# A change to a kernel

A Trainium2 kernel in raw Bass. Each change is traced through the code before it is run; then its result is given, and at the end why.

## The inputs

The reference program's inputs, by name, type and shape:

~~~text
L0_attn_inputs: float32 [2, 2048, 1024]
L0_attn_conv_w: float32 [3, 1024, 768]
L0_attn_conv_b: float32 [768]
L0_attn_wq: float32 [256, 16, 64]
L0_attn_bq: float32 [16, 64]
L0_attn_wk: float32 [256, 16, 64]
L0_attn_bk: float32 [16, 64]
L0_attn_wv: float32 [256, 16, 64]
L0_attn_bv: float32 [16, 64]
L0_attn_wo: float32 [16, 64, 256]
L0_attn_bo: float32 [256]
L0_attn_proj_w: float32 [256, 1024]
L0_attn_proj_b: float32 [1024]
L0_ffn_W_base: float32 [1024, 1024]
L0_ffn_b_base: float32 [1024]
L0_ffn_W_gate: float32 [8, 1024]
L0_ffn_W_thr: float32 [1, 1024]
L0_ffn_b_thr: float32 [1]
L0_ffn_A: float32 [8, 16, 1024]
L0_ffn_B: float32 [8, 1024, 16]
~~~

## The kernel

This version passes the check below. Parts that the changes do not touch are left out, as marked.

~~~python
from contextlib import ExitStack
import numpy as np
import concourse.bass as bass
from concourse import mybir
F32 = mybir.dt.float32
F32R = mybir.dt.float32r
ALU = mybir.AluOpType
ACT = mybir.ActivationFunctionType
AX_X = mybir.AxisListType.X
P = 128
BATCH, SEQ, DM = 2, 2048, 1024
TOK = BATCH * SEQ
STAGES = 3
TAPS = 3
WB = 256
HEADS, DH = 16, 64
# ... lines 17 to 19 left out
ST = 512
NST = TOK // ST
ST_SEQ = SEQ // ST
BLK = ST // P
NBLK = TOK // P
CC = DM // P
CF = 3 * WB // P
KC = WB // P
HP = HEADS // 2
WIN = ST + TAPS - 1
XS = 4
# ... lines 31 to 39 left out
EPS = 1e-5
# ... lines 41 to 44 left out
HI, LO = 0, 1
PASSES = ((HI, HI), (HI, LO), (LO, HI))
class AttentionStart:
# ... lines 48 to 50 left out
    def __init__(self, ctx, nc):
        def sb(name, shape, dt):
            return ctx.enter_context(nc.sbuf_tensor(name, shape, dt))
        def sem(name):
            return ctx.enter_context(nc.semaphore(name))
        NW, TILE = self.NW, CF * ST
        self.arena = sb("weights", [P, ARENA], F32R)
# ... lines 58 to 62 left out
        self.ident = sb("identity", [P, P], F32)
        self.bq, self.bk = sb("q_bias", [P, HP], F32), sb("k_bias", [P, HP], F32)
        self.bv, self.bo = sb("v_bias_rows", [P, HE], F32), sb("o_bias", [P, KC], F32)
# ... lines 66 to 71 left out
        self.w_hi, self.w_lo = sem("attn_w_hi"), sem("attn_w_lo")
# ... lines 73 to 76 left out
def conv_phase(nc, xT, conv_w, conv_b, convT, attn, attn_w, q_bias, k_bias, v_bias, o_bias):
    COLS = SF * P
    PAIRS = ST // 2
    LAST_UNIT = UNITS - 1
    with ExitStack() as ctx:
        def sb(name, shape, dt):
            return ctx.enter_context(nc.sbuf_tensor(name, shape, dt))
        def sem(name):
            return ctx.enter_context(nc.semaphore(name))
# ... lines 86 to 102 left out
        w_hi, w_lo = sem("conv_w_hi"), sem("conv_w_lo")
# ... lines 104 to 108 left out
        out_ready = sem("conv_out_ready")
# ... lines 110 to 124 left out
        def _(sp):
            def unit(t, sweep, u):
                for c in range(CC):
# ... lines 128 to 130 left out
                    if sweep is not None:
                        n = CC * sweep + c
                        if n >= 2:
                            sp.wait_ge(w_lo, 2 * (n - 1))
# ... lines 135 to 137 left out
            def store(u):
                sp.wait_ge(out_ready, SF * u + SF)
                sp.dma_start(convT[u], out[:]).then_inc(stored, 16)
            sp.dma_start(bias[:], conv_b).then_inc(bias_loaded, 16)
            for sweep in range(SWEEPS):
# ... lines 143 to 145 left out
                if sweep == SWEEPS - 1:
                    sp.dma_start(attn.stage, attn_w[attn.WV]).then_inc(attn.stage_loaded, 16)
                    sp.wait_ge(w_lo, 2 * SWEEPS * CC)
# ... lines 149 to 152 left out
                    for b, src in ((attn.bq, q_bias), (attn.bk, k_bias), (attn.bv, v_bias.partition_broadcast(P)),
                                   (attn.bo, o_bias)):
                        sp.dma_start(b[:], src).then_inc(attn.bias_loaded, 16)
                unit(NST - 1, None, NST * sweep + NST - 1)
            for n, before in ((attn.WK, attn.WV), (attn.WO, attn.WK)):
                sp.wait_ge(attn.w_lo, before + 1)
# ... lines 159 to 161 left out
        def _(pool):
            nc.gpsimd.memset(attn.mask[:], 0.0).then_inc(attn.zeroed, 1)
            nc.gpsimd.memset(attn.ident[:], 0.0).then_inc(attn.zeroed, 1)
            for n in range(SWEEPS * CC):
# ... lines 166 to 169 left out
                nc.gpsimd.tensor_tensor(wsum[:], raw[:, 0, :], raw[:, 2, :], ALU.add).then_inc(w_sum, 1)
                pool.wait_ge(w_sum, n + 1)
                if n > 1:
                    pool.wait_ge(w_lo, 2 * (n - 1))
                nc.gpsimd.tensor_tensor(mix[:, 0, :], wsum[:], raw[:, 1, :], ALU.add).then_inc(w_mix, 1)
                nc.gpsimd.tensor_tensor(mix[:, 1, :], wsum[:], raw[:, 1, :], ALU.subtract).then_inc(w_mix, 1)
            pool.wait_ge(attn.zeroed, 2)
            nc.gpsimd.affine_select(out=attn.mask[:], in_=attn.mask[:], compare_op=ALU.is_ge, fill=MASKED, base=0,
                                    pattern=[[-1, P]], channel_multiplier=1).then_inc(attn.masks, 1)
            nc.gpsimd.affine_select(out=attn.ident[:], in_=attn.ident[:], compare_op=ALU.not_equal, fill=1.0, base=0,
                                    pattern=[[-1, P]], channel_multiplier=1).then_inc(attn.masks, 1)
        @block.scalar
        def _(act):
            def split_weights(n, c, i):
                if n >= CC:
                    wait_used(act, NST - 1, c)
                if i == 0:
                    act.wait_ge(w_loaded[n % 2], 16 * (n // 2 + 1))
                    nc.scalar.activation(w[:, c, HI, 0:2, :], wraw[:, n % 2, 0:TAPS:2, :], ACT.Copy).then_inc(w_hi, 1)
                else:
                    act.wait_ge(w_mix, 2 * n + 2)
                    nc.scalar.activation(w[:, c, HI, 2:4, :], wmix[:, n % 2, :, :], ACT.Copy, scale=0.5).then_inc(w_hi, 1)
# ... lines 192 to 224 left out
            def split_attn(n, raw, loaded, count):
                act.wait_ge(loaded, count)
                wait_free(act, attn.start[n], attn.start[n] + 2 * attn.NW)
                nc.scalar.activation(attn.w[n][:, HI, :], raw, ACT.Copy).then_inc(attn.w_hi, 1)
# ... lines 229 to 236 left out
        def _(dve):
            def mix(u, c):
                even, odd, src = xraw[:, c % XS, 0, :], xraw[:, c % XS, 1, :], xraw[:, c % XS, :, :]
                dst = xmix[:, c % 2, :, :]
# ... lines 241 to 245 left out
                nc.vector.tensor_tensor(dst[:, 3, :], even[:, 1:PAIRS + 1], odd[:, 0:PAIRS],
                                        ALU.subtract).then_inc(x_mix, 1)
            def split_x(u, c):
                dve.wait_ge(x_hi, CC * u + c + 1)
                nc.vector.tensor_tensor(xs[:, c % XS, LO, :, :], xmix[:, c % 2, :, :],
                                        xs[:, c % XS, HI, :, :].bitcast(F32), ALU.subtract).then_inc(x_lo, 1)
            def split_weights(n, c):
                dve.wait_ge(w_hi, 2 * n + 1)
                nc.vector.tensor_tensor(w[:, c, LO, 0:2, :], wraw[:, n % 2, 0:TAPS:2, :],
                                        w[:, c, HI, 0:2, :].bitcast(F32), ALU.subtract).then_inc(w_lo, 1)
                dve.wait_ge(w_hi, 2 * n + 2)
                nc.vector.scalar_tensor_tensor(out=w[:, c, LO, 2:4, :], in0=wmix[:, n % 2, :, :], scalar=0.5,
                                               in1=w[:, c, HI, 2:4, :].bitcast(F32), op0=ALU.mult,
                                               op1=ALU.subtract).then_inc(w_lo, 1)
            def finish(u):
                if not (isinstance(u, int) and u == 0):
                    dve.wait_ge(stored, 16 * u)
                for f in range(SF):
                    count = SF * u + f + 1
                    dve.wait_ge(mid_ready, 2 * count)
                    nc.vector.tensor_tensor(midmix[:, f, 0, :], mid[:, f, 0, :], mid[:, f, 1, :],
                                            ALU.add).then_inc(mid_mixed, 1)
                    nc.vector.tensor_tensor(midmix[:, f, 1, :], mid[:, f, 0, :], mid[:, f, 1, :],
                                            ALU.subtract).then_inc(mid_mixed, 1)
                    dve.wait_ge(mid_mixed, 2 * count)
                    nc.vector.tensor_tensor(out[:, f, 0:ST:2], midmix[:, f, 0, :], acc[f][0][:, 0, :], ALU.add)
                    nc.vector.tensor_tensor(out[:, f, 1:ST:2], midmix[:, f, 1, :], acc[f][0][:, 1, :],
                                            ALU.subtract).then_inc(out_ready, 1)
            def unit(u, sweep, last=False):
                for c in range(CC):
# ... lines 276 to 294 left out
                    if c == CC - 1:
                        split_attn(attn.WQ, wq_raw)
                        split_attn(attn.WK, attn.stage)
                        for n, (a, b) in enumerate((attn.V, attn.K, attn.Q)):
                            dve.wait_ge(attn.c_hi, n + 1)
                            nc.vector.tensor_tensor(attn.cs[:, LO, a:b, :], attn.craw[:, a:b, :],
                                                    attn.cs[:, HI, a:b, :].bitcast(F32), ALU.subtract).then_inc(attn.c_lo, 1)
            def split_attn(n, raw):
                dve.wait_ge(attn.w_hi, n + 1)
                nc.vector.tensor_tensor(attn.w[n][:, LO, :], raw, attn.w[n][:, HI, :].bitcast(F32),
                                        ALU.subtract).then_inc(attn.w_lo, 1)
# ... lines 306 to 314 left out
        def _(pe):
# ... lines 316 to 324 left out
            def unit(u, sweep):
                for c in range(CC):
                    if sweep is not None:
                        pe.wait_ge(w_lo, 2 * (CC * sweep + c) + 1)
                    pe.wait_ge(x_lo, CC * u + c + 1)
                    for f in range(SF):
                        if c == 0 and not (isinstance(u, int) and u == 0):
# ... lines 332 to 334 left out
                            pe.wait_ge(out_ready, SF * (u - 1) + f + 1)
                        last = products(u, c, f, (0, 1) if c == 0 or sweep is not None else range(PROD))
                    if sweep is not None:
                        pe.wait_ge(w_lo, 2 * (CC * sweep + c) + 2)
# ... lines 339 to 346 left out
class FfnStart:
    LATE = 2
    def __init__(self, ctx, nc, attn, proj_w, ffn_w, lora_b):
        def sb(name, shape, dt):
            return ctx.enter_context(nc.sbuf_tensor(name, shape, dt))
        def sem(name):
            return ctx.enter_context(nc.semaphore(name))
# ... lines 354 to 360 left out
        self.wp = [parts(attn.start[attn.WV] + 2 * DM * k, DM) for k in range(KC)]
        self.wf = [parts(wq + 2 * WCOLS * k, WCOLS) for k in range(kept)]
        self.wf += [pair[:, 2 * WCOLS * k:2 * WCOLS * (k + 1)].rearrange("p (i n) -> p i n", i=2) for k in range(self.LATE)]
        self.wb = parts(attn.start[attn.WO] + 2 * attn.NW, DM)
        wo = attn.start[attn.WO]
        self.x1T = attn.arena[:, wo:wo + 4 * DM].rearrange("p (i h k n) -> p i h k n", i=2, h=2, k=CC)
# ... lines 367 to 369 left out
        p = [(proj_w[k], self.wp[k], DM) for k in range(KC)]
        self.weights = [(lora_b, self.wb, DM)] + p + f
        self.AFTER_V, self.AFTER_QK = 1, 1 + KC
        self.KEPT = len(self.weights) - self.LATE
        raw = attn.craw[:].rearrange("p f n -> p (f n)")
        self.xt = raw[:, 0:2 * DM].rearrange("p (i n) -> p i n", i=2)
        self.yr = raw[:, 2 * DM:2 * DM + 2 * KC * P].rearrange("p (i k n) -> p i k n", i=2, k=KC)
# ... lines 377 to 389 stand in the diff
        def sb(name, shape, dt):
            return ctx.enter_context(nc.sbuf_tensor(name, shape, dt))
        def psum(name):
            return ctx.enter_context(nc.psum_tensor(name, [P, ST], F32))
        def sem(name):
            return ctx.enter_context(nc.semaphore(name))
        w, cs, craw = attn.w, attn.cs, attn.craw
        mask, ident = attn.mask, attn.ident
        bq, bk, bv, bo = attn.bq, attn.bk, attn.bv, attn.bo
        v = sb("v_heads", [P, BLK, HE], F32)
        q, k = ffn.q, ffn.k
        probs = sb("scores_and_probs", [P, 2, 2 * BLK, P], F32)
# ... lines 402 to 410 left out
        ps_o, ps_v = psum("ps_heads_out"), psum("ps_v")
# ... lines 412 to 418 left out
        w_hi, w_lo = attn.w_hi, attn.w_lo
        c_loaded, c_hi, c_lo = attn.c_loaded, attn.c_hi, attn.c_lo
        v_done, v_ready = sem("v_done"), sem("v_ready")
        k_zeroed = sem("k_zeroed")
# ... lines 423 to 436 left out
        def pair(t, s):
            return HP * t + s
        def exists(t, s):
            return not isinstance(t, int) or 0 <= pair(t, s) < PAIRS
        def tiles(eng, tile):
            tile(0)
            with eng.Fori(1, NST - 1) as t:
                tile(t)
            tile(NST - 1)
# ... lines 446 to 452 stand in the diff
        @block.sync
        def _(sp):
            def load_conv(t):
                sp.wait_ge(c_lo, 3 * t)
                for sweep in range(2):
                    part = slice(sweep * CF // 2, (sweep + 1) * CF // 2)
                    sp.dma_start(craw[:, part, :], convT[t + sweep * NST]).then_inc(c_loaded, 16)
            def store(t):
                sp.wait_ge(y_ready, KC * t + KC)
                sp.dma_start(yT[t], y).then_inc(stored, 16)
# ... lines 463 to 469 left out
            for i in range(2):
                sp.dma_start(ffn.yr[:, i, :, :], y_blocks[i]).then_inc(ffn.y_loaded[i], 16)
                sp.dma_start(ffn.xt[:, i, :], x[i]).then_inc(ffn.x_loaded[i], 16)
            sp.dma_start(ffn.pb[:], proj_b.partition_broadcast(P)).then_inc(ffn.pb_loaded, 16)
            for n, (src, _, cols) in enumerate(ffn.weights):
# ... lines 475 to 485 stand in the diff
            pool.wait_ge(k_zeroed, 4)
            pool.wait_ge(w_hi, attn.WO + 1)
            nc.gpsimd.tensor_tensor(w[attn.WO][:, LO, :], attn.stage, w[attn.WO][:, HI, :].bitcast(F32),
                                    ALU.subtract).then_inc(w_lo, 1)
            with pool.Fori(1, NST) as t:
                for n, (a, b) in ((0, V), (2, Q)):
                    pool.wait_ge(c_hi, 3 * t + n + 1)
                    pool.wait_ge(c_lo, 3 * t + n)
                    nc.gpsimd.tensor_tensor(cs[:, LO, a:b, :], craw[:, a:b, :], cs[:, HI, a:b, :].bitcast(F32),
                                            ALU.subtract).then_inc(c_lo, 1)
            pool.wait_ge(ffn.pb_loaded, 16)
            for i in range(2):
                pool.wait_ge(ffn.x_loaded[i], 16)
                nc.gpsimd.tensor_tensor(ffn.xt[:, i, :], ffn.xt[:, i, :], ffn.pb[:], ALU.add).then_inc(ffn.xb_ready, 1)
            for n in range(1, ffn.KEPT):
# ... lines 501 to 510 stand in the diff
                for a, b in parts:
                    nc.scalar.activation(cs[:, HI, a:b, :], craw[:, a:b, :], ACT.Copy).then_inc(c_hi, 1)
# ... lines 513 to 521 left out
            def exp(g, s):
                for h in range(2):
                    act.wait_ge(ntop_ready, 2 * g + h + 1)
                    for i in range(h * BLK, (h + 1) * BLK):
                        last = nc.scalar.activation(probs[:, s % 2, i, :], probs[:, s % 2, i, :], ACT.Exp,
# ... lines 527 to 535 left out
            def out(t):
                act.wait_ge(stored, 16 * (UNITS + t))
                for m in range(KC):
                    act.wait_ge(y_done, KC * t + m + 1)
                    nc.scalar.activation(y[:, m, :], ps_y[m][:], ACT.Identity, bias=bo[:, m:m + 1]).then_inc(y_ready, 1)
            def split_ffn(n):
                _, dst, cols = ffn.weights[n]
                act.wait_ge(ffn.w_loaded[n % STAGES], 16 * (n // STAGES + 1))
                if n >= ffn.AFTER_V:
                    act.wait_ge(v_done, PAIRS)
                if n >= ffn.AFTER_QK:
                    act.wait_ge(qk_done, 2 * PAIRS)
                nc.scalar.activation(dst[:, HI, :], ffn.stage[n % STAGES][:, 0:cols], ACT.Copy,
                                     scale=SCALING if n == 0 else 1.0).then_inc(ffn.w_hi, 1)
            def split_y():
                for i in range(2):
                    act.wait_ge(ffn.y_loaded[i], 16)
                    nc.scalar.activation(ffn.ys[:, i, HI, :, :], ffn.yr[:, i, :, :], ACT.Copy).then_inc(ffn.y_hi, 1)
            def tile(t):
                for s in range(HP):
# ... lines 556 to 564 left out
                    if s == QK_SPLIT and exists(t, HP):
                        act.wait_ge(qk_done, 2 * pair(t, HP))
# ... lines 567 to 582 left out
            nc.scalar.activation(w[attn.WO][:, HI, :], attn.stage, ACT.Copy).then_inc(w_hi, 1)
# ... lines 584 to 590 left out
        def _(dve):
            def split_k(t):
# ... lines 593 to 595 left out
                nc.vector.tensor_tensor(cs[:, LO, a:b, :], craw[:, a:b, :], cs[:, HI, a:b, :].bitcast(F32),
                                        ALU.subtract).then_inc(c_lo, 1)
            def v_out(n, b, cols):
                dve.wait_ge(v_done, n + 1)
                nc.vector.tensor_tensor(v[:, b, cols], ps_v[:], bv[:, cols], ALU.add).then_inc(v_ready, 1)
            def qk_out(g, s):
# ... lines 602 to 609 left out
                nc.vector.scalar_tensor_tensor(out=q[:, s % 2, LO, :], in0=ps_qt[:], scalar=bq[:, s:s + 1],
                                               in1=q[:, s % 2, HI, :].bitcast(F32), op0=ALU.add,
                                               op1=ALU.subtract).then_inc(q_ready, 1)
            def mask_max(g, s):
                for h in range(2):
                    dve.wait_ge(s_done, 2 * g + h + 1)
                    dve.sem_inc(scores_seen, 1)
# ... lines 617 to 624 left out
                    nc.vector.tensor_scalar(ntop[:, s % 2, half], top[:, s % 2, half], -SCORE_SCALE, None,
                                            ALU.mult).then_inc(ntop_ready, 1)
            def normalize(g, s):
# ... lines 628 to 630 left out
                nc.vector.tensor_tensor(probs[:, s % 2, :, :], probs[:, s % 2, :, :],
                                        inv[:, s % 2, :].unsqueeze(2).broadcast_to([P, 2 * BLK, P]),
                                        ALU.mult).then_inc(normed, 1)
# ... lines 634 to 636 left out
            def heads_out(g, s):
                dve.wait_ge(o_hi, g + 1)
                nc.vector.tensor_tensor(oT[:, s % 2, LO, :], ps_o[:], oT[:, s % 2, HI, :].bitcast(F32),
                                        ALU.subtract).then_inc(o_lo, 1)
# ... lines 641 to 654 stand in the diff
                    nc.vector.tensor_tensor(ffn.ys[:, i, LO, :, :], ffn.yr[:, i, :, :],
                                            ffn.ys[:, i, HI, :, :].bitcast(F32), ALU.subtract).then_inc(ffn.y_lo, 1)
            def tile(t):
                for s in range(HP):
                    normalize(pair(t, s), s)
                    if exists(t, s + 2):
                        qk_out(pair(t, s + 2), (s + 2) % HP)
                    if exists(t, s + 1):
                        mask_max(pair(t, s + 1), s + 1)
                    if s == QK_SPLIT and exists(t, HP):
                        split_k(t + 1)
                    probsT_out(pair(t, s))
                    if s < BLK or exists(t, HP):
                        v_out(*v_group(t, s))
                    if exists(t, s - 1):
                        heads_out(pair(t, s - 1), s - 1)
# ... lines 671 to 678 stand in the diff
            v_out(0, 0, slice(0, ST))
            qk_out(0, 0)
            v_out(1, 1, slice(0, ST))
            qk_out(1, 1)
            dve.wait_ge(attn.masks, 2)
            mask_max(0, 0)
# ... lines 685 to 693 stand in the diff
                if not (isinstance(n, int) and n == 0):
                    pe.wait_ge(v_ready, n)
                i = 0
                for kc in range(KC):
                    for a, c in PASSES:
                        last = nc.tensor.matmul(ps_v[:], cs[:, a, V[0] + kc, b * P:(b + 1) * P], wqkv(attn.WV, c, kc, cols),
# ... lines 700 to 735 left out
            def weigh_v(g, s, groups, first):
                pe.wait_ge(t0_ready, g + 1)
                pe.wait_ge(t1_ready, g + 1)
                pe.wait_ge(v_ready, groups)
                if not first:
                    pe.wait_ge(o_lo, g)
                for j in range(2):
                    head = slice((2 * s + j) * DH, (2 * s + j + 1) * DH)
                    for b in range(BLK):
                        cols = slice(b * P, (b + 1) * P)
                        last = nc.tensor.matmul(ps_o[j * DH:(j + 1) * DH, cols], v[:, b, head], probsT[:, j, cols],
                                                start=True, stop=True)
                last.then_inc(o_done, 1)
            def add_out(t, g, s, first):
                pe.wait_ge(o_lo, g + 1)
                if s == 0 and not first:
                    pe.wait_ge(y_ready, KC * t)
                for m in range(KC):
                    for i, (a, c) in enumerate(PASSES):
                        last = nc.tensor.matmul(ps_y[m][:], wo(a, s, slice(m * P, (m + 1) * P)), oT[:, s % 2, c, :],
# ... lines 756 to 761 stand in the diff
                    g = pair(t, s)
                    if exists(t, s + 2):
                        project_qk(g + 2, (s + 2) % HP, (k_ready, q_ready) if zero and s == 0 else (t1_ready, t0_ready),
                                   2 if zero and s == 0 else g, t + 1 if s + 2 == HP else None)
                    if exists(t, s + 1):
                        make_scores(g + 1, s + 1, False)
# ... lines 768 to 773 stand in the diff
                            pe.wait_ge(c_lo, 3 * (t + 1) + 1)
                        project_v(*v_group(t, s))
                    if zero and s == 2:
                        pe.wait_ge(w_lo, attn.WO + 1)
                    if exists(t, s - 2):
                        add_out(t if s >= 2 else t - 1, g - 2, (s - 2) % HP, zero)
            pe.wait_ge(w_lo, attn.WK + 1)
            pe.wait_ge(c_lo, 3)
            project_v(0, 0, slice(0, ST))
            project_qk(0, 0)
            project_v(1, 1, slice(0, ST))
# ... lines 785 to 787 left out
            for b in range(2, BLK):
                project_v(b, b, slice(0, ST))
            pe.wait_ge(attn.masks, 2)
            tiles(pe, tile)
# ... lines 792 to 798 stand in the diff
        def psum(name):
            return ctx.enter_context(nc.psum_tensor(name, [P, ST], F32))
        def sem(name):
            return ctx.enter_context(nc.semaphore(name))
# ... lines 803 to 819 stand in the diff
        den = sb("gate_denominators", [P, 2], F32)
        inv = sb("gate_inverses", [P, 2], F32)
        adapted = sb("gate_adapted", [P, EXPERTS], F32)
        wts = sb("gate_weights", [P, EXPERTS], F32)
        wsum = sb("gate_sum", [P, 3], F32)
        hw = sb("h_weighted", [P, ER], F32)
        hT = sb("h_weighted_T", [P, 2, P], F32R)
        ps_a = [psum("ps_a0"), psum("ps_a1")]
# ... lines 828 to 843 stand in the diff
        hg_ready, ngm_ready, ge_ready = sem("h_gate_ready"), sem("gate_max_ready"), sem("gate_exp_ready")
        gate_step = sem("gate_step")
        hw_ready, hT_done = sem("h_weighted_ready"), sem("h_weighted_T_done")
        hT_hi, hT_lo = sem("h_weighted_T_hi"), sem("h_weighted_T_lo")
# ... lines 848 to 854 stand in the diff
            with eng.Fori(2, NBLK // 2 - 2) as m:
                for par in range(2):
                    window(2 * m + par, par, None)
            for i in range(NBLK - 4, NBLK):
                window(i, i % 2, i)
        def last(n, d):
            return n is not None and n + d >= NBLK
        @block.sync
        def _(sp):
            def load(i, par):
                sp.wait_ge(res1_ready, 2 * i - 2)
                sp.dma_start(xt[:, par, :], x[i]).then_inc(x_loaded[par], 16)
                sp.wait_ge(y_lo, i - 1)
                sp.dma_start(yr[:, par, :, :], yT[i]).then_inc(y_loaded[par], 16)
            def store(i, par):
                sp.wait_ge(out_ready, i + 1)
                sp.dma_start(out[i], ot[:, par, :]).then_inc(stored[par], 16)
# ... lines 872 to 876 left out
            for b, src in ((bb[:], b_base), (bt[:, 0:1], b_thr)):
                sp.dma_start(b, src.partition_broadcast(P)).then_inc(bias_loaded, 16)
# ... lines 879 to 881 left out
            store(NBLK - 1, 1)
            for par in range(2):
                sp.wait_ge(stored[par], 16 * (NBLK // 2))
        @block.gpsimd
        def _(pool):
            def add_proj_b(i, par):
                pool.wait_ge(x_loaded[par], 8 * (i - par) + 16)
                nc.gpsimd.tensor_tensor(xt[:, par, :], xt[:, par, :], pb[:], ALU.add).then_inc(xb_ready, 1)
            def add_base_b(i, par, reuse):
# ... lines 891 to 927 stand in the diff
                act.wait_ge(y_loaded[par], 8 * (i - par) + 16)
                act.wait_ge(proj_done, 2 * (i - 1))
                nc.scalar.activation(ys[:, par, HI, :, :], yr[:, par, :, :], ACT.Copy).then_inc(y_hi, 1)
# ... lines 931 to 939 left out
            def split_xT(i, par):
                for h in range(2):
                    act.wait_ge(xT_done, 2 * i + h + 1)
                    nc.scalar.activation(x1T[:, par, HI, 4 * h:4 * h + 4, :], ps_a[h][:], ACT.Copy).then_inc(xT_hi, 1)
            def window(i, par, n):
# ... lines 945 to 947 left out
                if not last(n, 1):
                    split_xT(i + 1, 1 - par)
                split_hT(i, par)
            for n in range(ffn.KEPT, len(ffn.weights)):
                _, dst, cols = ffn.weights[n]
                act.wait_ge(ffn.w_loaded[n % STAGES], 16 * (n // STAGES + 1))
                nc.scalar.activation(dst[:, HI, :], ffn.stage[n % STAGES][:, 0:cols], ACT.Copy).then_inc(ffn.w_hi, 1)
            act.wait_ge(bias_loaded, 32)
            nc.scalar.mul(bt[:, 1:2], bt[:, 0:1], -1.0).then_inc(bt_ready, 1)
            act.wait_ge(bt_ready, 1)
            split_xT(0, 0)
# ... lines 959 to 987 stand in the diff
                dve.wait_ge(x1b_ready, i + 1)
                dve.wait_ge(base_done, i + 1)
                for n, (a, b) in enumerate(BANKS):
                    b = min(b, DM)
# ... lines 992 to 1002 stand in the diff
                                        ALU.subtract).then_inc(y_lo, 1)
            def gate(i, par):
                base = GATE_STEPS * i
# ... lines 1006 to 1010 left out
                nc.vector.tensor_scalar(den[:, 1:2], den[:, 1:2], 1.0, 1.0 / MAX_THRESHOLD, ALU.add,
                                        ALU.mult).then_inc(gate_step, 1)
                dve.wait_ge(gate_step, base + 1)
                nc.vector.reciprocal(inv[:], den[:]).then_inc(gate_step, 1)
                dve.wait_ge(gate_step, base + 2)
                nc.vector.tensor_scalar(adapted[:], ge[:], inv[:, 0:1], inv[:, 1:2], ALU.mult,
                                        ALU.subtract).then_inc(gate_step, 1)
                dve.wait_ge(gate_step, base + 3)
                nc.vector.tensor_scalar(wts[:], adapted[:], 0.0, None, ALU.max).then_inc(gate_step, 1)
                dve.wait_ge(gate_step, base + 4)
                nc.vector.tensor_reduce(wsum[:, 0:1], wts[:], AX_X, ALU.add).then_inc(gate_step, 1)
                dve.wait_ge(gate_step, base + 5)
                nc.vector.scalar_tensor_tensor(out=wsum[:, 1:2], in0=wsum[:, 0:1], scalar=0.0, in1=wsum[:, 0:1],
                                               op0=ALU.is_equal, op1=ALU.add).then_inc(gate_step, 1)
                dve.wait_ge(gate_step, base + 6)
                nc.vector.reciprocal(wsum[:, 2:3], wsum[:, 1:2]).then_inc(gate_step, 1)
                dve.wait_ge(gate_step, base + 7)
                nc.vector.scalar_tensor_tensor(
# ... lines 1029 to 1031 left out
                    op0=ALU.mult, op1=ALU.mult).then_inc(hw_ready, 1)
            def split_hT(i, par):
                dve.wait_ge(hT_hi, i + 1)
                nc.vector.tensor_tensor(hT[:, LO, :], ps_f[par][2][:, HT0:HT0 + P], hT[:, HI, :].bitcast(F32),
                                        ALU.subtract).then_inc(hT_lo, 1)
            def split_xT(i, par):
                for h in range(2):
                    dve.wait_ge(xT_hi, 2 * i + h + 1)
                    part = slice(4 * h, 4 * h + 4)
                    nc.vector.tensor_tensor(x1T[:, par, LO, part, :], ps_a[h][:].rearrange("p (c n) -> p c n", c=4),
                                            x1T[:, par, HI, part, :].bitcast(F32), ALU.subtract).then_inc(xT_lo, 1)
            def window(i, par, n):
                if not last(n, 1):
                    first_norm(i + 1, 1 - par, n != 0, ps_f[1] if n == 0 else ps_a)
# ... lines 1046 to 1050 left out
                if not last(n, 1):
                    split_xT(i + 1, 1 - par)
                split_hT(i, par)
                if n != 0:
                    second_norm(i - 1, 1 - par, n is None or n >= 3)
# ... lines 1056 to 1067 stand in the diff
        @block.tensor
        def _(pe):
            def project(i, par, banks=ps_a):
                pe.wait_ge(y_lo, i + 1)
# ... lines 1072 to 1096 stand in the diff
                                              skip_group_check=True)
                if n == 2:
                    mm.then_inc(gate_done, 1)
            def transpose_h(i, par):
                pe.wait_ge(hw_ready, i + 1)
                nc.tensor.matmul(ps_f[par][2][:, HT0:HT0 + P], hw[:], ident[:], is_transpose=True, start=False,
                                 stop=True, skip_group_check=True).then_inc(hT_done, 1)
            def experts(i, par):
                pe.wait_ge(hT_lo, i + 1)
                for n, (a0, b0) in enumerate(BANKS):
                    b0 = min(b0, DM)
                    for k, (a, b) in enumerate(PASSES):
                        mm = nc.tensor.matmul(ps_f[par][n][:, 0:b0 - a0], hT[:, a, :], wb[:, b, a0:b0],
                                              start=False, stop=(k == 2), skip_group_check=True)
                mm.then_inc(base_done, 1)
            def window(i, par, n):
                pe.wait_ge(xT_lo, 2 * i + 2)
                if n is None or n >= 2:
                    pe.wait_ge(res2_ready, 3 * (i - 1))
                base(i, par, 2, range(CC))
                base(i, par, 0, range(CC))
                if not last(n, 1):
                    transpose_x1(i + 1, 1 - par)
                base(i, par, 1, range(CC // 2))
                transpose_h(i, par)
                base(i, par, 1, range(CC // 2, CC))
# ... lines 1123 to 1133 stand in the diff
    yT = nc.dram_tensor("yT_scratch", [P, KC, TOK], F32).ap()
    with ExitStack() as ctx:
        attn = AttentionStart(ctx, nc)
        conv_phase(nc, ins["xT"], ins["conv_w"], ins["conv_b"], convT, attn, ins["attn_w"], ins["q_bias"],
# ... lines 1138 to 1144 stand in the diff
    def __getitem__(self, t):
        return self.ap[:, :, bass.ds(t * self.width, self.width)]
def kernel(**inputs):
# ... lines 1148 to 1151 left out
    padded = np.zeros((BATCH, DM, SEQ + TAPS - 1), x.dtype)
    padded[:, :, 1:SEQ + 1] = x.transpose(0, 2, 1)
    xT = np.stack([padded[t // ST_SEQ, :, (t % ST_SEQ) * ST:(t % ST_SEQ) * ST + WIN] for t in range(NST)])
# ... lines 1155 to 1181 left out
    ins = {k: nc.dram_tensor(f"in_{k}", v.shape, mybir.dt.from_np(v.dtype), kind="ExternalInput").ap() for k, v in arrays.items()}
# ... lines 1183 to 1186 left out
~~~

## The check

Each version is built for the chip and then run in the instruction-level simulator with its race detector on. The run must end, and the outputs must be finite and agree with the reference within bounds. A version can fail by a data race, a semaphore race, a deadlock, NaN or inf, wrong values, a read of memory that it has not written, or a refusal by the build. The simulator fills memory that was never written with NaN and refuses most reads of bytes that still belong to an earlier tile. The race detector takes semaphore waits and drains, with what follows from them, as order. Queue order serves between TensorE's matmuls and transposes, except in the row-tile case below; on another engine it does not order a compute instruction's write after an earlier compute instruction's read, whatever the distance. It also counts as data races, when nothing orders them, two engines on one PSUM bank and 32-partition quadrant, reads included; two matmuls from different row tiles of one tiling mode into one bank and quadrant; and two Pool instructions in which different Q7 cores both read or both write the same 16 partitions, the cores being counted from each operand's start partition. A wait on an engine's compute instruction covers its earlier compute instructions. Most reads of SBUF or PSUM bytes last written under another tensor's name are refused, padding included.

## Change 1, to the kernel above

~~~diff
--- before.py
+++ after.py
@@ -377,13 +377,60 @@
         self.ys = sb("y_split", [P, 2, 2, KC, P], F32R)
         self.pb = sb("proj_b_rows", [P, DM], F32)
         self.w_loaded = [sem(f"ffn_w_loaded{i}") for i in range(STAGES)]
-        self.w_hi, self.w_lo = sem("ffn_w_hi"), sem("ffn_w_lo")
+        self.w_hi = sem("ffn_w_hi")
+        self.w_lo = [sem(f"ffn_w_lo{n}") for n in range(len(self.weights))]
         self.pb_loaded = sem("proj_b_loaded")
         self.x_loaded = [sem(f"x_tile_loaded{i}") for i in range(2)]
         self.y_loaded = [sem(f"y_loaded{i}") for i in range(2)]
         self.xb_ready = sem("x_plus_bias_ready")
         self.y_hi, self.y_lo = sem("y_hi"), sem("y_lo")
         self.attn_stored = attn.stored
+        self.proj_done = sem("proj_done")
+        self.res1_ready = sem("res1_ready")
+        self.stats = sb("ln_stats", [P, 2, 2, 6], F32)
+        self.mv = sb("ln_mean_var", [P, 2, 2], F32)
+        self.var_eps, self.rstd = sb("ln_var_eps", [P, 2], F32), sb("ln_rstd", [P, 2], F32)
+        self.minus_half, self.eps = sb("minus_half", [P, 1], F32), sb("eps", [P, 1], F32)
+        self.consts = sem("ln_consts_ready")
+        self.ln_step = [sem(f"ln{k + 1}_step") for k in range(2)]
+        self.var_ready = [sem(f"ln{k + 1}_var_ready") for k in range(2)]
+        self.rstd_ready = [sem(f"ln{k + 1}_rstd_ready") for k in range(2)]
+        self.stats_seen = sem("ln_stats_seen")
+        self.x1_ready = sem("x1_ready")
+        self.first_x1 = attn.bv
+    LN_STEPS = 3
+    def project_half(self, nc, i, par, h, bank):
+        n = 0
+        for kc in range(KC):
+            for a, b in PASSES:
+                mm = nc.tensor.matmul(bank[:], self.ys[:, par, a, kc, :], self.wp[kc][:, b, h * ST:(h + 1) * ST],
+                                      start=(n == 0), stop=(n == 5))
+                n += 1
+        mm.then_inc(self.proj_done, 1)
+    def add_half(self, nc, dve, i, par, h, bank, res):
+        if h == 0:
+            dve.wait_ge(self.xb_ready, i + 1)
+        dve.wait_ge(self.proj_done, 2 * i + h + 1)
+        cols = slice(h * ST, (h + 1) * ST)
+        nc.vector.tensor_tensor(res[:, cols], bank[:], self.xt[:, par, cols], ALU.add).then_inc(self.res1_ready, 1)
+    def ln_stats(self, nc, dve, i, k, src):
+        step = self.ln_step[k]
+        for h in range(2):
+            nc.vector.bn_stats(self.stats[:, k, h, :], src[:, h * ST:(h + 1) * ST]).then_inc(step, 1)
+        dve.wait_ge(step, self.LN_STEPS * i + 2)
+        dve.sem_inc(self.stats_seen, 1)
+        nc.vector.bn_aggr(self.mv[:, k, :], self.stats[:, k, :, :]).then_inc(step, 1)
+    def ln_apply(self, nc, dve, i, k, src, dst, ready):
+        dve.wait_ge(self.ln_step[k], self.LN_STEPS * i + 3)
+        dve.wait_ge(self.rstd_ready[k], i + 1)
+        nc.vector.tensor_scalar(dst, src, self.mv[:, k, 0:1], self.rstd[:, k:k + 1], ALU.subtract,
+                                ALU.mult).then_inc(ready, 1)
+    def inverse_root(self, nc, pool, i, k):
+        pool.wait_ge(self.ln_step[k], self.LN_STEPS * i + 3)
+        nc.gpsimd.tensor_tensor(self.var_eps[:, k:k + 1], self.mv[:, k, 1:2], self.eps[:], ALU.add).then_inc(self.var_ready[k], 1)
+        pool.wait_ge(self.var_ready[k], i + 1)
+        nc.gpsimd.tensor_tensor(self.rstd[:, k:k + 1], self.var_eps[:, k:k + 1], self.minus_half[:],
+                                ALU.pow).then_inc(self.rstd_ready[k], 1)
 def attention_phase(nc, convT, attn, yT, ffn, x, y_blocks, proj_b):
     PAIRS = NST * HP
     with ExitStack() as ctx:
@@ -446,7 +493,9 @@
         def is_last(t):
             return isinstance(t, int) and t == NST - 1
         FFN_STEPS = ((0,), (), (), (1,), (2,), (3, 4), (5,), (6, 7))
-        FFN_END, VECTOR_SHARE = (8,), (4, 6, 8)
+        FFN_END, VECTOR_SHARE = (8,), (4, 8)
+        PROJECT_STEP = HP - 2
+        first_res = probs[:, 0, :, :].rearrange("p n k -> p (n k)")
         Y_STEP = 2
         def v_group(t, s):
             return pair(t, s) + BLK, s % BLK, slice(ST, 2 * ST) if s < BLK else slice(0, ST)
@@ -475,11 +524,14 @@
                 if n == ffn.AFTER_V:
                     store(NST - 2)
                 if n >= STAGES:
-                    sp.wait_ge(ffn.w_lo, n - STAGES + 1)
+                    sp.wait_ge(ffn.w_lo[n - STAGES], 1)
                 sp.dma_start(ffn.stage[n % STAGES][:, 0:cols], src).then_inc(ffn.w_loaded[n % STAGES], 16)
             store(NST - 1)
         @block.gpsimd
         def _(pool):
+            nc.gpsimd.memset(ffn.minus_half[:], -0.5).then_inc(ffn.consts, 1)
+            nc.gpsimd.memset(ffn.eps[:], EPS).then_inc(ffn.consts, 1)
+            pool.wait_ge(ffn.consts, 2)
             for i in range(2):
                 for j in range(2):
                     nc.gpsimd.memset(k[rows(1 - j), i, :, :, j, :].bitcast(F32), 0.0).then_inc(k_zeroed, 1)
@@ -501,10 +553,11 @@
                 if n in VECTOR_SHARE:
                     continue
                 _, dst, cols = ffn.weights[n]
+                if n == ffn.KEPT - 2:
+                    ffn.inverse_root(nc, pool, 0, 0)
                 pool.wait_ge(ffn.w_hi, n + 1)
-                pool.wait_ge(ffn.w_lo, n)
                 nc.gpsimd.tensor_tensor(dst[:, LO, :], ffn.stage[n % STAGES][:, 0:cols], dst[:, HI, :].bitcast(F32),
-                                        ALU.subtract).then_inc(ffn.w_lo, 1)
+                                        ALU.subtract).then_inc(ffn.w_lo[n], 1)
         @block.scalar
         def _(act):
             def split(parts):
@@ -641,14 +694,13 @@
             def split_ffn(n):
                 _, dst, cols = ffn.weights[n]
                 dve.wait_ge(ffn.w_hi, n + 1)
-                dve.wait_ge(ffn.w_lo, n)
                 nc.vector.tensor_tensor(dst[:, LO, :], ffn.stage[n % STAGES][:, 0:cols], dst[:, HI, :].bitcast(F32),
-                                        ALU.subtract).then_inc(ffn.w_lo, 1)
+                                        ALU.subtract).then_inc(ffn.w_lo[n], 1)
             def split_b():
                 raw, hi, lo = ffn.stage[0][:, 0:DM], ffn.wb[:, HI, :].bitcast(F32), ffn.wb[:, LO, :]
                 dve.wait_ge(ffn.w_hi, 1)
                 nc.vector.scalar_tensor_tensor(out=lo, in0=raw, scalar=SCALING, in1=hi, op0=ALU.mult,
-                                               op1=ALU.subtract).then_inc(ffn.w_lo, 1)
+                                               op1=ALU.subtract).then_inc(ffn.w_lo[0], 1)
             def split_y():
                 for i in range(2):
                     dve.wait_ge(ffn.y_hi, i + 1)
@@ -671,8 +723,10 @@
                     if is_last(t):
                         if s == 0:
                             split_b()
-                        if s >= 6:
-                            split_ffn(VECTOR_SHARE[s - 6])
+                        if s >= PROJECT_STEP:
+                            ffn.add_half(nc, dve, 0, 0, s - PROJECT_STEP, ps_v, first_res)
+                        if s == PROJECT_STEP:
+                            split_ffn(VECTOR_SHARE[0])
                         if s == Y_STEP:
                             split_y()
             dve.wait_ge(attn.bias_loaded, 64)
@@ -685,9 +739,12 @@
             for b in range(2, BLK):
                 v_out(b, b, slice(0, ST))
             tiles(dve, tile)
+            dve.wait_ge(ffn.res1_ready, 2)
+            ffn.ln_stats(nc, dve, 0, 0, first_res)
             heads_out(PAIRS - 1, HP - 1)
-            for n in VECTOR_SHARE[2:]:
-                split_ffn(n)
+            dve.wait_ge(v_ready, PAIRS)
+            ffn.ln_apply(nc, dve, 0, 0, first_res, ffn.first_x1[:], ffn.x1_ready)
+            split_ffn(VECTOR_SHARE[1])
         @block.tensor
         def _(pe):
             def project_v(n, b, cols):
@@ -756,6 +813,15 @@
                                                 start=(s == 0 and i == 0), stop=(s == HP - 1 and i == 2))
                     if s == HP - 1:
                         last.then_inc(y_done, 1)
+            def project_first(h):
+                if h == 0:
+                    pe.wait_ge(ffn.y_lo, 1)
+                    for n in range(ffn.AFTER_V, ffn.AFTER_QK):
+                        pe.wait_ge(ffn.w_lo[n], 1)
+                    pe.wait_ge(v_ready, PAIRS)
+                else:
+                    pe.wait_ge(ffn.res1_ready, 1)
+                ffn.project_half(nc, 0, 0, h, ps_v)
             def tile(t):
                 zero = isinstance(t, int) and t == 0
                 for s in range(HP):
@@ -768,6 +834,8 @@
                     if exists(t, s - 1):
                         weigh_v(g - 1, (s - 1) % HP, pair(t, BLK) if 1 <= s <= BLK else
                                 pair(t, 2 * BLK) if s else pair(t, 0), zero and s == 1)
+                    if is_last(t) and s >= PROJECT_STEP:
+                        project_first(s - PROJECT_STEP)
                     transpose_probs(g, s, g + 3 if exists(t, s + 2) else PAIRS)
                     if s < BLK or exists(t, HP):
                         if s == BLK:
@@ -792,7 +860,7 @@
             weigh_v(PAIRS - 1, HP - 1, pair(NST, 0), False)
             for g in (PAIRS - 2, PAIRS - 1):
                 add_out(NST - 1, g, g % HP, False)
-def ffn_phase(nc, x, yT, ffn, b_base, b_thr, out):
+def ffn_phase(nc, x, yT, attn, ffn, b_base, b_thr, out):
     with ExitStack() as ctx:
         def sb(name, shape, dt):
             return ctx.enter_context(nc.sbuf_tensor(name, shape, dt))
@@ -803,17 +871,13 @@
         wp, wf, wb = ffn.wp, ffn.wf, ffn.wb
         pb, bb = ffn.pb, sb("base_b_rows", [P, DM], F32)
         bt = sb("thr_b", [P, 2], F32)
-        ident = sb("identity2", [P, P], F32)
+        ident = attn.ident
         xt, yr, ys = ffn.xt, ffn.yr, ffn.ys
-        x1 = sb("x1", [P, 2, DM], F32)
+        x1 = [ffn.first_x1, sb("x1_odd", [P, DM], F32)]
         x1b = sb("x1_plus_bias", [P, 2, DM], F32)
         x1T = ffn.x1T
         res = sb("residual_sum", [P, 2, DM], F32)
         ot = sb("out_tile", [P, 2, DM], F32)
-        stats = sb("ln_stats", [P, 2, 2, 6], F32)
-        mv = sb("ln_mean_var", [P, 2, 2], F32)
-        var_eps, rstd = sb("ln_var_eps", [P, 2], F32), sb("ln_rstd", [P, 2], F32)
-        minus_half, eps = sb("minus_half", [P, 1], F32), sb("eps", [P, 1], F32)
         hg = sb("h_and_gate", [P, LAST - P], F32)
         ngm = sb("gate_neg_max", [P, 1], F32)
         ge = sb("gate_exp", [P, EXPERTS], F32)
@@ -828,16 +892,11 @@
         ps_f = [[psum(f"ps_f{i}{n}") for n in range(3)] for i in range(2)]
         HT0 = LAST
         bias_loaded, bt_ready = sem("ffn_bias_loaded"), sem("thr_b_negated")
-        id_zeroed, id_ready = sem("identity_zeroed"), sem("identity_ready")
         x_loaded, y_loaded = ffn.x_loaded, ffn.y_loaded
         xb_ready, y_hi, y_lo = ffn.xb_ready, ffn.y_hi, ffn.y_lo
-        proj_done = sem("proj_done")
-        res1_ready, res2_ready = sem("res1_ready"), sem("res2_ready")
-        ln1_step, ln2_step = sem("ln1_step"), sem("ln2_step")
-        var_ready = [sem(f"ln{k + 1}_var_ready") for k in range(2)]
-        rstd_ready = [sem(f"ln{k + 1}_rstd_ready") for k in range(2)]
-        stats_seen = sem("ln_stats_seen")
-        x1_ready, x1b_ready = sem("x1_ready"), sem("x1b_ready")
+        proj_done, res1_ready, x1_ready = ffn.proj_done, ffn.res1_ready, ffn.x1_ready
+        res2_ready = sem("res2_ready")
+        x1b_ready = sem("x1b_ready")
         xT_done, xT_hi, xT_lo = sem("x1T_done"), sem("x1T_hi"), sem("x1T_lo")
         gate_done = sem("gate_done")
         base_done = sem("moe_done")
@@ -848,7 +907,7 @@
         out_ready = sem("out_ready")
         stored = [sem(f"out_stored{i}") for i in range(2)]
         block = ctx.enter_context(nc.Block())
-        LN_STEPS, GATE_STEPS = 3, 7
+        GATE_STEPS = 7
         def windows(eng, window):
             for i in range(4):
                 window(i, i % 2, i)
@@ -891,37 +950,24 @@
                 pool.wait_ge(x1_ready, i + 1)
                 if reuse:
                     pool.wait_ge(res2_ready, 3 * (i - 1))
-                nc.gpsimd.tensor_tensor(x1b[:, par, :], x1[:, par, :], bb[:], ALU.add).then_inc(x1b_ready, 1)
-            def inverse_root(i, k):
-                pool.wait_ge((ln1_step, ln2_step)[k], 3 * i + 3)
-                nc.gpsimd.tensor_tensor(var_eps[:, k:k + 1], mv[:, k, 1:2], eps[:], ALU.add).then_inc(var_ready[k], 1)
-                pool.wait_ge(var_ready[k], i + 1)
-                nc.gpsimd.tensor_tensor(rstd[:, k:k + 1], var_eps[:, k:k + 1], minus_half[:],
-                                        ALU.pow).then_inc(rstd_ready[k], 1)
+                nc.gpsimd.tensor_tensor(x1b[:, par, :], x1[par][:], bb[:], ALU.add).then_inc(x1b_ready, 1)
             def window(i, par, n):
                 if not last(n, 1):
-                    inverse_root(i + 1, 0)
+                    ffn.inverse_root(nc, pool, i + 1, 0)
                 if not last(n, 2):
                     add_proj_b(i + 2, par)
                 if n != 0:
-                    inverse_root(i - 1, 1)
+                    ffn.inverse_root(nc, pool, i - 1, 1)
                 if not last(n, 1):
                     add_base_b(i + 1, 1 - par, n != 0)
-            nc.gpsimd.memset(ident[:], 0.0).then_inc(id_zeroed, 1)
-            nc.gpsimd.memset(minus_half[:], -0.5).then_inc(id_zeroed, 1)
-            nc.gpsimd.memset(eps[:], EPS).then_inc(id_zeroed, 1)
-            pool.wait_ge(id_zeroed, 3)
-            nc.gpsimd.affine_select(out=ident[:], in_=ident[:], compare_op=ALU.not_equal, fill=1.0, base=0,
-                                    pattern=[[-1, P]], channel_multiplier=1).then_inc(id_ready, 1)
             _, dst, cols = ffn.weights[ffn.KEPT]
             pool.wait_ge(ffn.w_hi, ffn.KEPT + 1)
             nc.gpsimd.tensor_tensor(dst[:, LO, :], ffn.stage[ffn.KEPT % STAGES][:, 0:cols], dst[:, HI, :].bitcast(F32),
-                                    ALU.subtract).then_inc(ffn.w_lo, 1)
-            inverse_root(0, 0)
+                                    ALU.subtract).then_inc(ffn.w_lo[ffn.KEPT], 1)
             pool.wait_ge(bias_loaded, 32)
             add_base_b(0, 0, False)
             windows(pool, window)
-            inverse_root(NBLK - 1, 1)
+            ffn.inverse_root(nc, pool, NBLK - 1, 1)
         @block.scalar
         def _(act):
             def split_y(i, par):
@@ -959,29 +1005,15 @@
             windows(act, window)
         @block.vector
         def _(dve):
-            def ln_stats(i, k, src, step):
+            def first_norm(i, par, reuse, banks=ps_a):
                 for h in range(2):
-                    nc.vector.bn_stats(stats[:, k, h, :], src[:, h * ST:(h + 1) * ST]).then_inc(step, 1)
-                dve.wait_ge(step, LN_STEPS * i + 2)
-                dve.sem_inc(stats_seen, 1)
-                nc.vector.bn_aggr(mv[:, k, :], stats[:, k, :, :]).then_inc(step, 1)
-            def ln_apply(i, k, src, dst, step, ready):
-                dve.wait_ge(step, LN_STEPS * i + 3)
-                dve.wait_ge(rstd_ready[k], i + 1)
-                nc.vector.tensor_scalar(dst, src, mv[:, k, 0:1], rstd[:, k:k + 1], ALU.subtract,
-                                        ALU.mult).then_inc(ready, 1)
-            def first_norm(i, par, reuse, banks=ps_a):
-                dve.wait_ge(xb_ready, i + 1)
-                for h in range(2):
-                    dve.wait_ge(proj_done, 2 * i + h + 1)
-                    cols = slice(h * ST, (h + 1) * ST)
-                    nc.vector.tensor_tensor(res[:, 0, cols], banks[h][:], xt[:, par, cols], ALU.add).then_inc(res1_ready, 1)
+                    ffn.add_half(nc, dve, i, par, h, banks[h], res[:, 0, :])
                 dve.wait_ge(res1_ready, 2 * i + 2)
                 if reuse:
                     dve.wait_ge(xT_done, 2 * i - 2)
                     dve.wait_ge(x1b_ready, i - 1)
-                ln_stats(i, 0, res[:, 0, :], ln1_step)
-                ln_apply(i, 0, res[:, 0, :], x1[:, par, :], ln1_step, x1_ready)
+                ffn.ln_stats(nc, dve, i, 0, res[:, 0, :])
+                ffn.ln_apply(nc, dve, i, 0, res[:, 0, :], x1[par][:], x1_ready)
             def second_sum(i, par):
                 if not (isinstance(i, int) and i == 0):
                     dve.wait_ge(out_ready, i)
@@ -992,11 +1024,11 @@
                     nc.vector.tensor_tensor(res[:, 1, a:b], ps_f[par][n][:, 0:b - a], x1b[:, par, a:b],
                                             ALU.add).then_inc(res2_ready, 1)
                 dve.wait_ge(res2_ready, 3 * i + 3)
-                ln_stats(i, 1, res[:, 1, :], ln2_step)
+                ffn.ln_stats(nc, dve, i, 1, res[:, 1, :])
             def second_norm(i, par, reuse):
                 if reuse:
                     dve.wait_ge(stored[par], 8 * (i - par))
-                ln_apply(i, 1, res[:, 1, :], ot[:, par, :], ln2_step, out_ready)
+                ffn.ln_apply(nc, dve, i, 1, res[:, 1, :], ot[:, par, :], out_ready)
             def split_y(i, par):
                 dve.wait_ge(y_hi, i + 1)
                 nc.vector.tensor_tensor(ys[:, par, LO, :, :], yr[:, par, :, :], ys[:, par, HI, :, :].bitcast(F32),
@@ -1056,12 +1088,10 @@
             def split_late(n):
                 _, dst, cols = ffn.weights[n]
                 dve.wait_ge(ffn.w_hi, n + 1)
-                dve.wait_ge(ffn.w_lo, n)
                 nc.vector.tensor_tensor(dst[:, LO, :], ffn.stage[n % STAGES][:, 0:cols], dst[:, HI, :].bitcast(F32),
-                                        ALU.subtract).then_inc(ffn.w_lo, 1)
-            first_norm(0, 0, False)
+                                        ALU.subtract).then_inc(ffn.w_lo[n], 1)
+            split_xT(0, 0)
             split_late(len(ffn.weights) - 1)
-            split_xT(0, 0)
             windows(dve, window)
             second_sum(NBLK - 1, 1)
             second_norm(NBLK - 1, 1, True)
@@ -1072,25 +1102,19 @@
                 if not (isinstance(i, int) and i < 2):
                     pe.wait_ge(xT_lo, 2 * i)
                 for h in range(2):
-                    n = 0
-                    for kc in range(KC):
-                        for a, b in PASSES:
-                            mm = nc.tensor.matmul(banks[h][:], ys[:, par, a, kc, :], wp[kc][:, b, h * ST:(h + 1) * ST],
-                                                  start=(n == 0), stop=(n == 5))
-                            n += 1
-                    mm.then_inc(proj_done, 1)
+                    ffn.project_half(nc, i, par, h, banks[h])
             def transpose_x1(i, par):
                 pe.wait_ge(x1_ready, i + 1)
                 for h in range(2):
                     for c in range(4):
                         mm = nc.tensor.transpose(ps_a[h][:, c * P:(c + 1) * P],
-                                                 x1[:, par, (4 * h + c) * P:(4 * h + c + 1) * P], ident[:])
+                                                 x1[par][:, (4 * h + c) * P:(4 * h + c + 1) * P], ident[:])
                     mm.then_inc(xT_done, 1)
             def base(i, par, n, kcs):
                 a0, b0 = BANKS[n]
                 for kc in kcs:
                     if n == 2 and isinstance(i, int) and i == 0 and kc >= CC - ffn.LATE:
-                        pe.wait_ge(ffn.w_lo, ffn.KEPT + kc - (CC - ffn.LATE) + 1)
+                        pe.wait_ge(ffn.w_lo[ffn.KEPT + kc - (CC - ffn.LATE)], 1)
                     for k, (a, b) in enumerate(PASSES):
                         mm = nc.tensor.matmul(ps_f[par][n][:, 0:b0 - a0], x1T[:, par, a, kc, :], wf[kc][:, b, a0:b0],
                                               start=(kc == 0 and k == 0), stop=(n == 2 and kc == CC - 1 and k == 2),
@@ -1123,11 +1147,10 @@
                 experts(i, par)
                 if not last(n, 2):
                     project(i + 2, par)
-            pe.wait_ge(ffn.w_lo, ffn.KEPT)
-            project(0, 0)
+            transpose_x1(0, 0)
             project(1, 1, ps_f[1])
-            pe.wait_ge(id_ready, 1)
-            transpose_x1(0, 0)
+            for n in range(ffn.KEPT):
+                pe.wait_ge(ffn.w_lo[n], 1)
             windows(pe, window)
 def build(nc, ins, out):
     convT = nc.dram_tensor("convT_scratch", [2 * NST, P, CF // 2, ST], F32).ap()
@@ -1138,7 +1161,7 @@
                    ins["k_bias"], ins["v_bias"], ins["o_bias"])
         ffn = FfnStart(ctx, nc, attn, ins["proj_w"], ins["ffn_w"], ins["lora_b"])
         attention_phase(nc, convT, attn, TileColumns(yT, ST), ffn, ins["x"], TileColumns(yT, P), ins["proj_b"])
-        ffn_phase(nc, ins["x"], TileColumns(yT, P), ffn, ins["b_base"], ins["b_thr"], out)
+        ffn_phase(nc, ins["x"], TileColumns(yT, P), attn, ffn, ins["b_base"], ins["b_thr"], out)
 class TileColumns:
     def __init__(self, ap, width):
         self.ap, self.width = ap, width
~~~

### Trace

1. Hunks in order.
- FfnStart: `w_lo` becomes one semaphore per weight. LN tiles and semaphores move here, with `project_half`, `add_half`, `ln_stats`, `ln_apply`, `inverse_root`, and `first_x1 = attn.bv`.
- Attention constants: `VECTOR_SHARE` is (4, 8), `PROJECT_STEP` is 6, `first_res` is probs slot 0.
- Attention SP and Pool: per-weight waits, two memsets under `consts`, `inverse_root` before weight 7.
- Attention DVE: `add_half` at s = 6 and 7, then `ln_stats` and `ln_apply` after the tiles.
- Attention PE: `project_first` into `ps_v`.
- FFN phase: `ident = attn.ident`, `x1` becomes a two-entry list, block 0's projection and norm disappear, waits follow `w_lo[n]`.
- `build` passes `attn`.

2. Weight counts. `weights` holds lora_b, KC = 256/128 = 2 projections and CC = 8 ffn parts, so 11; KEPT = 9, AFTER_QK = 3. DVE splits 0, 4, 8; Pool takes 1, 2, 3, 5, 6, 7 (its loop skips VECTOR_SHARE); phase 3 takes 9 (Pool) and 10 (DVE). Each `w_lo[n]` gets exactly one increment. The stage reload `sp.wait_ge(ffn.w_lo[n - STAGES], 1)` waits for the low reader, which itself waited `w_hi >= n+1`, so the ACT reader is covered too. No two increments can satisfy one wait.

3. Is `ps_v` free at s = 6 of tile 7? `v_out` runs 4 times up front and 64 − 4 times in tiles, the last being n = pair(7,3)+4 = 63. `project_first(0)` has `pe.wait_ge(v_ready, PAIRS)`, 64, so every DVE read of that bank is over. Half 1 waits `res1_ready` 1, the increment on the DVE read of half 0. Both halves set `start=(n == 0)` and end at n = 5 for 2 × 3 matmuls. No bank overlap.

4. Are the projection's operands ready? `ys[:,0]` is covered by `y_lo` 1, from `split_y` at s = 2. `range(AFTER_V, AFTER_QK)` is weights 1 and 2, exactly `wp[0]` and `wp[1]`; their low parts imply the high parts. `xt` gets proj_b from Pool, and `add_half` waits `xb_ready` 1.

5. Does `add_half` overwrite live probabilities? `first_res` is `[P, 8*128]`, i.e. [128,1024]. At s = 6 the DVE order is normalize(6), mask_max(7) (slot 1), probsT_out(62), heads_out(61), add_half(0). PE issues `project_first(0)` before `transpose_probs(g, 6)`, so `proj_done` 1 says nothing of those transposes. What closes it must be `probsT_out`, whose wait lies in left-out lines. Half 0 writes blocks 0..3. `probsT_out` must await transposes to copy them. If it copies head 1's, a wait there covers the head 0 transposes as well when they are issued first. Half 1 waits `proj_done` 2, issued after `transpose_probs(62)`, so blocks 4..7 are certainly free. ACT's exp of pair 62 came before normalize. Nothing writes slot 0 afterwards, since s = 7 uses slot 1. This holds on the printed lines, with the half-0 wait inferred.

6. Is `bv` dead when `ln_apply` writes it? HE = 16·64 = 1024 = DM, so the shape fits. Its readers are `v_out` on DVE. Queue order would not order a write after a read there, but `dve.wait_ge(v_ready, PAIRS)` sits directly before the write. Phase 3 reads it under the same name. Closed.

7. LN chain for block 0. `res1_ready` 2 precedes bn_stats; `ln_step` 2 precedes bn_aggr; Pool waits 3, adds, waits `var_ready` 1, then pow gives `rstd_ready` 1, which `ln_apply` awaits. `eps` and `minus_half` are memset by Pool and awaited with `consts` 2. The Trainium skill's warning that consecutive Vector instructions can read stale data without a semaphore is met by these waits.

8. Deadlock around tile 7. ACT at s = 7 needs load 7, so `w_lo[4]`, given by DVE at the end of s = 6 after add_half(0). That needs PE's project_first(0), which needs weights 1 and 2 (ACT s = 3 and 4, then Pool). PE at s = 7 needs `res1_ready` 1, a DVE s = 6 result; DVE at s = 6 depends on PE transposes issued before project_first(1). Pool reaches `inverse_root` after weight 6: `w_hi` 7 from ACT s = 7, load 6 from `w_lo[3]`. It then waits for DVE's stats, which need nothing of Pool's weight 7. DVE's `heads_out(63)` precedes `ln_apply`, so PE's `add_out(63)` is not held by rstd. ACT's weight 8 needs load 8, so `w_lo[5]`, done. Loads 9 and 10 follow `w_lo[6]` and `w_lo[7]`, then store(7). No cycle.

9. Phase 3 start. `transpose_x1(0, 0)` waits `x1_ready` 1 and writes `ps_a`; `attn.ident` was awaited by PE itself through `attn.masks` 2. `project(1, 1, ps_f[1])` waits `y_lo` 2, and gives `proj_done` 3 and 4; `add_half(1)` waits exactly 3 and 4. Window 0 reads `ps_f[1]`, as passed. PE window 0 waits `xT_lo` 2 before transposing block 1 into `ps_a`. Weights 9 and 10 are awaited separately in `base`: kc = 6 gives `w_lo[9]`, kc = 7 gives `w_lo[10]`. DVE now runs split_xT(0,0) before split_late; ACT does both late highs before its split_xT, so both waits resolve.

10. Write-after-read across blocks. bn_aggr(1) overwrites `mv` read by ln_apply(0): x1_ready → PE → ACT → DVE's `xT_hi` wait orders it. Pool's inverse_root(1) waits `ln_step` 6, after ln_apply(0), so `rstd` is free. load(2) waits `res1_ready` 2, which is now block 0's attention-phase reads. split_y(2) on ACT waits `proj_done` 2, also block 0's. For a middle block, i = 10, `ln_step` counts 32 and 33 and `proj_done` 21 and 22, consistent. At i = 31 Pool waits `ln_step[1]` 96 = 3·31+3. Rewriting `x1[0]` at i = 2 waits `xT_done` 2 and `x1b_ready` 1.

11. Names and operands. The removed `id_ready`, `minus_half`, `stats` and `ln1_step` have no remaining printed user. `pow` and add on Pool stay in SBUF. Added attention-phase SBUF is about 136 bytes of payload per partition; phase 3 loses 4 KiB of `x1` and 512 bytes of identity. No sum can be formed, and growth is small. The semaphore total is not printed.

12. Weighing. No certain fault appears. The riskiest access is add_half(0) into probs slot 0 while pair 62's transposes are queued after the projection; DVE's preceding `probsT_out(pair(t, s))` closes it, with its wait line unseen. The next riskiest, `bv`, is closed by `dve.wait_ge(v_ready, PAIRS)`. The forecast is that the version passes; the leftover risk is a data race at that slot.

Verdict before the run: it passes the check (chance of passing: 80 in 100).

### Result

The version passed the check.

## Why change 1 passed

A near version failed with a data race:

~~~text
RaceCondition: Serialization hazard (Pool instruction with Q7 core 4 writing SBUF partitions 64-79 then Pool instruction with Q7 core 0 writing SBUF partitions 64-79): the earlier instruction is Pool instruction #59 and engine Pool is only synchronized with Pool instructions through #57 when the current instruction issues; two Q7 cores both reading, or both writing, the same 16 SBUF partitions at the same time can corrupt data and hang the Pool engine (seen on trn2 hardware). Make the Pool engine wait for the earlier instruction's completion before it issues the current one.
Earlier instruction:
[cut]
~~~

From that version to this one:

~~~diff
--- before.py
+++ after.py
@@ -532,8 +532,8 @@
             nc.gpsimd.memset(ffn.minus_half[:], -0.5).then_inc(ffn.consts, 1)
             nc.gpsimd.memset(ffn.eps[:], EPS).then_inc(ffn.consts, 1)
+            pool.wait_ge(ffn.consts, 2)
             for i in range(2):
                 for j in range(2):
                     nc.gpsimd.memset(k[rows(1 - j), i, :, :, j, :].bitcast(F32), 0.0).then_inc(k_zeroed, 1)
-            pool.wait_ge(ffn.consts, 2)
             pool.wait_ge(k_zeroed, 4)
             pool.wait_ge(w_hi, attn.WO + 1)
~~~

The most breakable place is the start of the Pool stream in the attention phase. The change puts memsets of `ffn.minus_half` and `ffn.eps`, both `[P, 1]` and so on all 128 partitions, before the `k` memsets on `rows(1 - j)`. Counted from start partition 0, core 4 writes partitions 64-79 in the first pair. The message shows a later instruction in which core 0 writes 64-79, so its operand starts at 64. That is likely the `k` memset at j = 0; the definition of `rows` is left out. The tiles differ in bytes, but the hazard concerns partitions.

The rule comes from the check and the message: two Pool instructions in which different cores both write the same 16 partitions need a wait or an explicit drain between them. The Trainium skill's GPSIMD page adds that consecutive Pool instructions are not a barrier between cores.

In the passing version `pool.wait_ge(ffn.consts, 2)` stands between the two groups. The near version placed it after the `k` loop, where it still protected the later reads of `eps` and `minus_half` but not the core overlap. Earlier #59 is likely the `eps` memset. `pool.wait_ge(k_zeroed, 4)` then separates the `k` memsets from the later Pool work.

On a chip. No chip run of this version is shown, and a pass in the simulator leaves that open.

The trace in hindsight. The forecast rested on steps 2 to 10, whose recounted values hold: 11 weights, `KEPT` 9, 64 `v_out` calls, `ln_step` 96 at i = 31. Yet the trace did not reach the place where the near version broke. Step 7 names the memsets "awaited with `consts` 2", but only as producers for `inverse_root`; the near version kept that order too and failed. No step compared the start partitions of the new memsets and the `k` memsets. Step 5 rested on the left-out wait in `probsT_out`, marked as inferred; the pass settles for the simulator that half 0 overwrites nothing live. It likewise settles step 11's unprinted space and semaphore totals as far as the build goes.

To carry over. When a change adds full-partition Pool memsets before Pool instructions whose operands start at another partition, recount the Q7 cores from each start and check that a completion wait or a drain stands between the two groups, even if their bytes are disjoint and a later wait covers the readers.
